# DLRM tower: index and bottom-row reloads split on the sync queue, with index-buffer reuse gated by a Pool-side semaphore

A Trainium2 kernel in raw Bass, reviewed for correctness before it was run.

## The reference

~~~python
import numpy as np
import jax
import jax.numpy as jnp
def _softmax(x, axis=-1):
    return jax.nn.softmax(x, axis=axis)
def _gelu(x):
    return jax.nn.gelu(x, approximate=True)
def _silu(x):
    return jax.nn.silu(x)
def _sigmoid(x):
    return jax.nn.sigmoid(x)
def _layernorm(x, axis=-1, eps=1e-05):
    m = jnp.mean(x, axis=axis, keepdims=True)
    v = jnp.var(x, axis=axis, keepdims=True)
    return (x - m) / jnp.sqrt(v + eps)
def _scatter_add(tgt, idx, src, axis=0):
    return tgt.at[idx].add(src)
def _segment_sum(src, seg, n):
    return jax.ops.segment_sum(src, seg, n)
kernel_name = 'mk_dlrm_tower_d1_rec_r8_5e6451'
def setup_inputs(seed: int=0):
    np.random.seed(seed)
    _w = jnp.asarray
    def _rec_inputs():
        import jax
        import jax.numpy as jnp
        _tk = jax.random.key(seed)
        ids = jnp.stack([jax.random.randint(jax.random.fold_in(_tk, 200 + f), (2048,), 0, v, jnp.int32) for f, v in enumerate([1000, 12500, 12500, 125000, 1000, 12500, 1250, 1000, 12500, 1000, 1250, 1250, 12500, 12500, 1250, 12500, 1000, 1000, 12500, 1250, 1000, 1000, 1250, 1250, 1250, 1000])], axis=1)
        tbl_0 = 0.05 * jax.random.normal(jax.random.fold_in(_tk, 500 + 0), (1000, 128), jnp.float32)
        tbl_1 = 0.05 * jax.random.normal(jax.random.fold_in(_tk, 500 + 1), (12500, 128), jnp.float32)
        tbl_2 = 0.05 * jax.random.normal(jax.random.fold_in(_tk, 500 + 2), (12500, 128), jnp.float32)
        tbl_3 = 0.05 * jax.random.normal(jax.random.fold_in(_tk, 500 + 3), (125000, 128), jnp.float32)
        tbl_4 = 0.05 * jax.random.normal(jax.random.fold_in(_tk, 500 + 4), (1000, 128), jnp.float32)
        tbl_5 = 0.05 * jax.random.normal(jax.random.fold_in(_tk, 500 + 5), (12500, 128), jnp.float32)
        tbl_6 = 0.05 * jax.random.normal(jax.random.fold_in(_tk, 500 + 6), (1250, 128), jnp.float32)
        tbl_7 = 0.05 * jax.random.normal(jax.random.fold_in(_tk, 500 + 7), (1000, 128), jnp.float32)
        tbl_8 = 0.05 * jax.random.normal(jax.random.fold_in(_tk, 500 + 8), (12500, 128), jnp.float32)
        tbl_9 = 0.05 * jax.random.normal(jax.random.fold_in(_tk, 500 + 9), (1000, 128), jnp.float32)
        tbl_10 = 0.05 * jax.random.normal(jax.random.fold_in(_tk, 500 + 10), (1250, 128), jnp.float32)
        tbl_11 = 0.05 * jax.random.normal(jax.random.fold_in(_tk, 500 + 11), (1250, 128), jnp.float32)
        tbl_12 = 0.05 * jax.random.normal(jax.random.fold_in(_tk, 500 + 12), (12500, 128), jnp.float32)
        tbl_13 = 0.05 * jax.random.normal(jax.random.fold_in(_tk, 500 + 13), (12500, 128), jnp.float32)
        tbl_14 = 0.05 * jax.random.normal(jax.random.fold_in(_tk, 500 + 14), (1250, 128), jnp.float32)
        tbl_15 = 0.05 * jax.random.normal(jax.random.fold_in(_tk, 500 + 15), (12500, 128), jnp.float32)
        tbl_16 = 0.05 * jax.random.normal(jax.random.fold_in(_tk, 500 + 16), (1000, 128), jnp.float32)
        tbl_17 = 0.05 * jax.random.normal(jax.random.fold_in(_tk, 500 + 17), (1000, 128), jnp.float32)
        tbl_18 = 0.05 * jax.random.normal(jax.random.fold_in(_tk, 500 + 18), (12500, 128), jnp.float32)
        tbl_19 = 0.05 * jax.random.normal(jax.random.fold_in(_tk, 500 + 19), (1250, 128), jnp.float32)
        tbl_20 = 0.05 * jax.random.normal(jax.random.fold_in(_tk, 500 + 20), (1000, 128), jnp.float32)
        tbl_21 = 0.05 * jax.random.normal(jax.random.fold_in(_tk, 500 + 21), (1000, 128), jnp.float32)
        tbl_22 = 0.05 * jax.random.normal(jax.random.fold_in(_tk, 500 + 22), (1250, 128), jnp.float32)
        tbl_23 = 0.05 * jax.random.normal(jax.random.fold_in(_tk, 500 + 23), (1250, 128), jnp.float32)
        tbl_24 = 0.05 * jax.random.normal(jax.random.fold_in(_tk, 500 + 24), (1250, 128), jnp.float32)
        tbl_25 = 0.05 * jax.random.normal(jax.random.fold_in(_tk, 500 + 25), (1000, 128), jnp.float32)
        _rk = jax.random.fold_in(_tk, 7)
        r_bottom_output = -0.000520686 + 1.00062 * jax.random.normal(jax.random.fold_in(_rk, 101), (2048, 128), jnp.float32)
        W_top1 = 0.0456912 * jax.random.normal(jax.random.fold_in(_tk, 801), (479, 512), jnp.float32)
        W_top2 = 0.0441942 * jax.random.normal(jax.random.fold_in(_tk, 802), (512, 256), jnp.float32)
        W_top3 = 0.0625 * jax.random.normal(jax.random.fold_in(_tk, 803), (256, 1), jnp.float32)
        b_top1 = jnp.zeros((512,), jnp.float32)
        b_top2 = jnp.zeros((256,), jnp.float32)
        return (r_bottom_output, ids, tbl_0, tbl_1, tbl_2, tbl_3, tbl_4, tbl_5, tbl_6, tbl_7, tbl_8, tbl_9, tbl_10, tbl_11, tbl_12, tbl_13, tbl_14, tbl_15, tbl_16, tbl_17, tbl_18, tbl_19, tbl_20, tbl_21, tbl_22, tbl_23, tbl_24, tbl_25, W_top1, b_top1, W_top2, b_top2, W_top3)
    r_bottom_output, ids, tbl_0, tbl_1, tbl_2, tbl_3, tbl_4, tbl_5, tbl_6, tbl_7, tbl_8, tbl_9, tbl_10, tbl_11, tbl_12, tbl_13, tbl_14, tbl_15, tbl_16, tbl_17, tbl_18, tbl_19, tbl_20, tbl_21, tbl_22, tbl_23, tbl_24, tbl_25, W_top1, b_top1, W_top2, b_top2, W_top3 = _rec_inputs()
    def _L0_rec_setup():
        import jax, jax.numpy as jnp
        import numpy as np
        NUM_FEATURES = 27
        _TRIU_I, _TRIU_J = np.triu_indices(NUM_FEATURES, k=1)
        key = jax.random.key(seed)
        k1, k2 = jax.random.split(key)
        bottom_output = jax.random.normal(k1, (2048, 128), dtype=jnp.float32)
        embeddings = jax.random.normal(k2, (2048, 26, 128), dtype=jnp.float32)
        return {'bottom_output': bottom_output, 'embeddings': embeddings}
    _L0_rec_all = _L0_rec_setup()
    _L0_rec_in = {k: v for k, v in _L0_rec_all.items() if k in ()}
    del _L0_rec_all
    return {'r_bottom_output': r_bottom_output, 'ids': ids, 'tbl_0': tbl_0, 'tbl_1': tbl_1, 'tbl_2': tbl_2, 'tbl_3': tbl_3, 'tbl_4': tbl_4, 'tbl_5': tbl_5, 'tbl_6': tbl_6, 'tbl_7': tbl_7, 'tbl_8': tbl_8, 'tbl_9': tbl_9, 'tbl_10': tbl_10, 'tbl_11': tbl_11, 'tbl_12': tbl_12, 'tbl_13': tbl_13, 'tbl_14': tbl_14, 'tbl_15': tbl_15, 'tbl_16': tbl_16, 'tbl_17': tbl_17, 'tbl_18': tbl_18, 'tbl_19': tbl_19, 'tbl_20': tbl_20, 'tbl_21': tbl_21, 'tbl_22': tbl_22, 'tbl_23': tbl_23, 'tbl_24': tbl_24, 'tbl_25': tbl_25, 'W_top1': W_top1, 'b_top1': b_top1, 'W_top2': W_top2, 'b_top2': b_top2, 'W_top3': W_top3}
def reference(r_bottom_output, ids, tbl_0, tbl_1, tbl_2, tbl_3, tbl_4, tbl_5, tbl_6, tbl_7, tbl_8, tbl_9, tbl_10, tbl_11, tbl_12, tbl_13, tbl_14, tbl_15, tbl_16, tbl_17, tbl_18, tbl_19, tbl_20, tbl_21, tbl_22, tbl_23, tbl_24, tbl_25, W_top1, b_top1, W_top2, b_top2, W_top3):
    import jax
    import jax.numpy as jnp
    def _L0_rec_ref(bottom_output, embeddings):
        import jax, jax.numpy as jnp
        import numpy as np
        NUM_FEATURES = 27
        _TRIU_I, _TRIU_J = np.triu_indices(NUM_FEATURES, k=1)
        all_emb = jnp.concatenate([bottom_output[:, None, :], embeddings], axis=1)
        gram = jnp.einsum('bfd,bgd->bfg', all_emb, all_emb)
        return gram[:, _TRIU_I, _TRIU_J]
    e = jnp.stack([tbl_0[ids[:, 0]], tbl_1[ids[:, 1]], tbl_2[ids[:, 2]], tbl_3[ids[:, 3]], tbl_4[ids[:, 4]], tbl_5[ids[:, 5]], tbl_6[ids[:, 6]], tbl_7[ids[:, 7]], tbl_8[ids[:, 8]], tbl_9[ids[:, 9]], tbl_10[ids[:, 10]], tbl_11[ids[:, 11]], tbl_12[ids[:, 12]], tbl_13[ids[:, 13]], tbl_14[ids[:, 14]], tbl_15[ids[:, 15]], tbl_16[ids[:, 16]], tbl_17[ids[:, 17]], tbl_18[ids[:, 18]], tbl_19[ids[:, 19]], tbl_20[ids[:, 20]], tbl_21[ids[:, 21]], tbl_22[ids[:, 22]], tbl_23[ids[:, 23]], tbl_24[ids[:, 24]], tbl_25[ids[:, 25]]], axis=1)
    z = _L0_rec_ref(r_bottom_output, e)
    z = z.reshape(z.shape[0], -1)
    h = jnp.concatenate([z, r_bottom_output], axis=1)
    h = jnp.maximum(h @ W_top1 + b_top1, 0.0)
    h = jnp.maximum(h @ W_top2 + b_top2, 0.0)
    y = h @ W_top3
    return y
_drawn_inputs = setup_inputs
def setup_inputs(seed=0):
    import zlib
    import numpy as np
    out = dict(_drawn_inputs(seed))
    spreads = {'b_top1': (0.0, 0.1), 'b_top2': (0.0, 0.1)}
    factors = {}
    for name, (base, spread) in spreads.items():
        noise = np.random.default_rng([zlib.crc32(name.encode()), seed]).standard_normal(out[name].shape)
        drawn = base * np.exp(spread * noise) if base else spread * noise
        out[name] = jnp.asarray(drawn.astype(out[name].dtype))
    for name, factor in factors.items():
        out[name] = (out[name] * factor).astype(out[name].dtype)
    return out
~~~

## The kernel before

This version passed the check below.

~~~python
import concourse.bass as bass
from concourse import mybir
from contextlib import ExitStack
def dlrm_tower(nc, bottom, ids, tables, w1, b1, w2, b2, w3, out):
    fp32 = mybir.dt.float32
    i32 = mybir.dt.int32
    ALU = mybir.AluOpType
    ACT = mybir.ActivationFunctionType
    B, D = bottom.shape
    NT = len(tables)
    F = NT + 1
    P = 128
    TILES = B // P
    PAIRS = TILES // 2
    GF = 4
    GROUPS = (F + GF - 1) // GF
    FP = GROUPS * GF
    H = F // 2
    W = F + H
    Q = 32
    KT = 3
    KP = F * H // KT
    N1, N2 = w1.shape[1], w2.shape[1]
    C1, C2 = N1 // P, N2 // P
    NP = 2 * P
    RB = 4
    A, V = "scalar", "vector"
    GROUP_BY = [A, A, V, A, A, V, A]
    USES = [(("group", k, g), GROUP_BY[g]) for k in range(2) for g in range(GROUPS)]
    USES += [(("z", 0), V), (("z", 1), V), (("h1", 0), A), (("h1", 1), A), (("h2",), A), (("y",), V)]
    NAMES = [name for name, _ in USES]
    BY = [by for _, by in USES]
    PER = {by: BY.count(by) for by in (A, V)}
    assert len(GROUP_BY) == GROUPS and len(USES) % RB == 0 and C1 == 4 and C2 * NP == 512
    ctx = ExitStack()
    with ctx:
        def sb(name, shape, dt):
            return ctx.enter_context(nc.sbuf_tensor(name, shape, dt))
        def sem(name):
            return ctx.enter_context(nc.semaphore(name))
        ident = sb("ident", [P, P], fp32)
        idx = sb("idx", [P, 2, NT], i32)
        e = sb("e", [P, 2, FP, D], fp32)
        eT = sb("eT", [P, 2, P, FP], fp32)
        rT = sb("rT", [P, NP], fp32)
        z = sb("z", [P, 2, Q, W], fp32)
        zc = sb("zc", [P, 2, F * H], fp32)
        zT = sb("zT", [KP, KT, NP], fp32)
        w1z = sb("w1z", [KP, KT, N1], fp32)
        w1r = sb("w1r", [D, N1], fp32)
        w2s = sb("w2s", [P, C1, N2], fp32)
        w3s = sb("w3s", [P, C2], fp32)
        b1s = sb("b1s", [P, C1], fp32)
        b2s = sb("b2s", [P, C2], fp32)
        h1 = sb("h1", [P, C1, NP], fp32)
        h2 = sb("h2", [P, C2, NP], fp32)
        y = sb("y", [1, B], fp32)
        ring = [ctx.enter_context(nc.psum_tensor(f"ring{i}", [P, 512], fp32)) for i in range(RB)]
        gram = [ctx.enter_context(nc.psum_tensor(f"gram{i}", [P, Q, 32], fp32)) for i in range(2)]
        s_ident0 = sem("ident_cleared")
        s_ident = sem("ident_ready")
        s_gclear = sem("gram_cleared")
        s_w = sem("weights_loaded")
        s_idx = [sem(f"idx_loaded{k}") for k in range(2)]
        s_r = [sem(f"bottom_loaded{k}") for k in range(2)]
        s_g = [[sem(f"gathered{k}_{g}") for g in range(GROUPS)] for k in range(2)]
        s_tr = sem("group_transposed")
        s_emptied = {A: sem("emptied_by_scalar"), V: sem("emptied_by_vector")}
        s_gram = sem("gram_done")
        s_z = sem("z_ready")
        s_zc = sem("pairs_packed")
        s_zp = sem("z_transposed")
        s_h1p = sem("h1_summed")
        s_h2p = sem("h2_summed")
        s_yp = sem("y_summed")
        s_out = sem("out_stored")
        s_tile_turn = sem("tile_turn")
        s_group_turn = sem("group_turn")
        def slots(g):
            return range(GF * g, min(GF * (g + 1), F))
        def bank(name):
            return ring[NAMES.index(name) % RB]
        def emptied(i, use):
            by = BY[use]
            return i * PER[by] + (PER[by] + BY[:use + 1].count(by))
        def wait_copied(engine, i, *names):
            for by in (A, V):
                last = max((n for n in map(NAMES.index, names) if BY[n] == by), default=None)
                if last is not None:
                    engine.wait_ge(s_emptied[by], emptied(i, last))
        def z_pairs(k):
            flat = z[:, k, :, :].rearrange("p f w -> p (f w)")
            skew = flat[:, 0:(Q * W) // (W + 1) * (W + 1)].rearrange("p (f w) -> p f w", w=W + 1)
            return skew[:, 0:F, 1:H + 1]
        def copy_group(engine_copy, k, g):
            n = len(slots(g))
            src = bank(("group", k, g))[:, 0:n * P].rearrange("p (f b) -> p b f", f=n)
            return engine_copy(eT[:, k, :, GF * g:GF * g + n], src)
        ids_t = ids.rearrange("(t p) f -> t p f", p=P)
        bottom_t = bottom.rearrange("(t p) d -> t p d", p=P)
        block = ctx.enter_context(nc.Block())
        @block.sync
        def _(sp):
            def loads(t, k):
                sp.dma_start(idx[:, k, :], ids_t[t]).then_inc(s_idx[k], 16)
                sp.dma_start(e[:, k, 0, :], bottom_t[t]).then_inc(s_r[k], 16)
            for k in range(2):
                loads(k, k)
            sp.dma_start(w1z[:], w1[0:KT * KP, :].rearrange("(m p) n -> p m n", p=KP)).then_inc(s_w, 16)
            sp.dma_start(w1r[:], w1[KT * KP:KT * KP + D, :]).then_inc(s_w, 16)
            sp.dma_start(w2s[:], w2.rearrange("(c p) n -> p c n", p=P)).then_inc(s_w, 16)
            with nc.allow_non_contiguous_dma(reason="small vectors"):
                sp.dma_start(w3s[:], w3.rearrange("(c p) o -> p (c o)", p=P)).then_inc(s_w, 16)
                sp.dma_start(b1s[:], b1.rearrange("(c p) -> p c", p=P)).then_inc(s_w, 16)
                sp.dma_start(b2s[:], b2.rearrange("(c p) -> p c", p=P)).then_inc(s_w, 16)
            with sp.Fori(1, PAIRS) as i:
                for k in range(2):
                    for g in range(GROUPS):
                        sp.wait_ge(s_g[k][g], i * (16 * len([s for s in slots(g) if s])))
                    sp.wait_ge(s_tr, (i - 1) * (2 * GROUPS) + k * GROUPS + 1)
                    sp.sem_inc(s_tile_turn, 1)
                    loads(i * 2 + k, k)
            wait_copied(sp, PAIRS - 1, ("y",))
            sp.dma_start(out.rearrange("b o -> o b"), y[:]).then_inc(s_out, 16)
            sp.wait_ge(s_out, 16)
        @block.gpsimd
        def _(pool):
            nc.gpsimd.memset(ident[:], 0.0).then_inc(s_ident0, 1)
            pool.wait_ge(s_ident0, 1)
            nc.gpsimd.affine_select(out=ident[:], in_=ident[:], compare_op=ALU.not_equal, fill=1.0,
                                    base=0, pattern=[[-1, P]], channel_multiplier=1).then_inc(s_ident, 1)
            def gathers(i, k, first):
                pool.wait_ge(s_idx[k], i * 16 + 16)
                pool.sem_inc(s_group_turn, 1)
                for g in range(GROUPS):
                    if not first:
                        pool.wait_ge(s_tr, (i - 1) * (2 * GROUPS) + (k * GROUPS + g + 1))
                        pool.sem_inc(s_group_turn, 1)
                    for s in slots(g):
                        if s:
                            nc.gpsimd.indirect_dma_start(
                                out=e[:, k, s, :], out_offset=None, in_=tables[s - 1],
                                in_offset=bass.IndirectOffsetOnAxis(ap=idx[:, k, s - 1:s], axis=0),
                            ).then_inc(s_g[k][g], 16)
            for k in range(2):
                gathers(0, k, True)
            with pool.Fori(1, PAIRS) as i:
                for k in range(2):
                    gathers(i, k, False)
        @block.tensor
        def _(pe):
            def take(i, name):
                n = NAMES.index(name)
                if n < RB:
                    pe.wait_ge(s_emptied[BY[n - RB]], emptied(i - 1, n - RB + len(USES)))
                else:
                    pe.wait_ge(s_emptied[BY[n - RB]], emptied(i, n - RB))
                return bank(name)
            def transposes(i, k):
                pe.wait_ge(s_r[k], i * 16 + 16)
                for g in range(GROUPS):
                    pe.wait_ge(s_g[k][g], (i + 1) * (16 * len([s for s in slots(g) if s])))
                    dst = take(i, ("group", k, g))
                    for n, s in enumerate(slots(g)):
                        last = nc.tensor.transpose(dst[:, n * P:(n + 1) * P], e[:, k, s, :], ident[:])
                    last.then_inc(s_tr, 1)
            def grams(i, k):
                wait_copied(pe, i, *[("group", k, g) for g in range(GROUPS)])
                pe.wait_ge(s_z, i * 2 + (k + 1))
                for q in range(Q):
                    for s in range(4):
                        v = eT[:, k, Q * s + q, 0:F]
                        last = nc.tensor.matmul(gram[k][Q * s:Q * s + F, q, 0:F], v, v, start=True, stop=True,
                                                skip_group_check=True)
                last.then_inc(s_gram, 1)
            def z_transposes(i, k):
                pe.wait_ge(s_zc, i * 2 + (k + 1))
                dst = take(i, ("z", k))
                for m in range(KT):
                    last = nc.tensor.transpose(dst[0:KP, m * P:(m + 1) * P], zc[:, k, m * KP:(m + 1) * KP], ident[:])
                last.then_inc(s_zp, 1)
            def mlp(i):
                wait_copied(pe, i, ("z", 0), ("z", 1))
                for u in range(2):
                    dst = take(i, ("h1", u))
                    for v in range(2):
                        c = 2 * u + v
                        o = dst[:, v * NP:(v + 1) * NP]
                        for m in range(KT):
                            nc.tensor.matmul(o, w1z[:, m, c * P:(c + 1) * P], zT[:, m, :],
                                             start=m == 0, stop=False)
                        last = nc.tensor.matmul(o, w1r[:, c * P:(c + 1) * P], rT[:], start=False, stop=True)
                    last.then_inc(s_h1p, 1)
                dst = take(i, ("h2",))
                wait_copied(pe, i, ("h1", 0), ("h1", 1))
                for v in range(C2):
                    for c in range(C1):
                        last = nc.tensor.matmul(dst[:, v * NP:(v + 1) * NP], w2s[:, c, v * P:(v + 1) * P],
                                                h1[:, c, :], start=c == 0, stop=c == C1 - 1)
                last.then_inc(s_h2p, 1)
                dst = take(i, ("y",))
                wait_copied(pe, i, ("h2",))
                for c in range(C2):
                    last = nc.tensor.matmul(dst[0:1, 0:NP], w3s[:, c:c + 1], h2[:, c, :],
                                            start=c == 0, stop=c == C2 - 1)
                last.then_inc(s_yp, 1)
            pe.wait_ge(s_ident, 1)
            pe.wait_ge(s_w, 16 * 6)
            with pe.Fori(0, PAIRS) as i:
                transposes(i, 0)
                grams(i, 0)
                transposes(i, 1)
                z_transposes(i, 0)
                grams(i, 1)
                z_transposes(i, 1)
                mlp(i)
        def copy_groups(engine, copy, by, i, k):
            engine.wait_ge(s_gram, i * 2 + k)
            for g in range(GROUPS):
                if GROUP_BY[g] == by:
                    engine.wait_ge(s_tr, i * (2 * GROUPS) + (k * GROUPS + g + 1))
                    if g == 0:
                        copy(rT[:, k * P:(k + 1) * P], bank(("group", k, g))[:, 0:P])
                    copy_group(copy, k, g).then_inc(s_emptied[by], 1)
        @block.scalar
        def _(act):
            act.wait_ge(s_w, 16 * 6)
            act.sem_inc(s_emptied[A], PER[A])
            def pack(i, k):
                act.wait_ge(s_z, i * 2 + (k + 3))
                nc.scalar.copy(zc[:, k, :].rearrange("p (f o) -> p f o", f=F), z_pairs(k)).then_inc(s_zc, 1)
            with act.Fori(0, PAIRS) as i:
                copy_groups(act, nc.scalar.copy, A, i, 0)
                pack(i, 0)
                copy_groups(act, nc.scalar.copy, A, i, 1)
                pack(i, 1)
                for u in range(2):
                    act.wait_ge(s_h1p, i * 2 + (u + 1))
                    for v in range(2):
                        c = 2 * u + v
                        last = nc.scalar.activation(h1[:, c, :], bank(("h1", u))[:, v * NP:(v + 1) * NP], ACT.Relu,
                                                    bias=b1s[:, c:c + 1])
                    last.then_inc(s_emptied[A], 1)
                act.wait_ge(s_h2p, i + 1)
                for v in range(C2):
                    last = nc.scalar.activation(h2[:, v, :], bank(("h2",))[:, v * NP:(v + 1) * NP], ACT.Relu,
                                                bias=b2s[:, v:v + 1])
                last.then_inc(s_emptied[A], 1)
        @block.vector
        def _(dve):
            nc.vector.memset(gram[0][:], 0.0)
            nc.vector.memset(gram[1][:], 0.0).then_inc(s_z, 2)
            dve.sem_inc(s_emptied[V], PER[V])
            def gram_rows(i, k):
                dve.wait_ge(s_gram, i * 2 + (k + 1))
                nc.vector.transpose(z[:, k, :, 0:F].rearrange("p f g -> p g f"),
                                    gram[k][:, :, 0:F].rearrange("p q g -> p g q"))
                nc.vector.transpose(z[:, k, :, F:W].rearrange("p f g -> p g f"),
                                    gram[k][:, :, 0:H].rearrange("p q g -> p g q")).then_inc(s_z, 1)
            def copy_pairs(i, k):
                dve.wait_ge(s_zp, i * 2 + (k + 1))
                nc.vector.tensor_copy(zT[:, :, k * P:(k + 1) * P],
                                      bank(("z", k))[0:KP, 0:KT * P].rearrange("p (m b) -> p m b", m=KT),
                                      ).then_inc(s_emptied[V], 1)
            with dve.Fori(0, PAIRS) as i:
                copy_groups(dve, nc.vector.tensor_copy, V, i, 0)
                gram_rows(i, 0)
                copy_groups(dve, nc.vector.tensor_copy, V, i, 1)
                copy_pairs(i, 0)
                gram_rows(i, 1)
                copy_pairs(i, 1)
                dve.wait_ge(s_yp, i + 1)
                nc.vector.tensor_copy(y[:, bass.ds(i * NP, NP)], bank(("y",))[0:1, 0:NP]).then_inc(s_emptied[V], 1)
def kernel(**inputs):
    import numpy as np
    import concourse.bacc as bacc
    from concourse.bass_utils import run_bass_kernel_spmd
    F, H = 27, 13
    place = {pair: n for n, pair in enumerate(zip(*np.triu_indices(F, k=1)))}
    order = [place[tuple(sorted((f, (f + o) % F)))] for f in range(F) for o in range(1, H + 1)]
    w1 = np.asarray(inputs["W_top1"])
    arrays = {"bottom": inputs["r_bottom_output"], "ids": inputs["ids"]}
    for t in range(F - 1):
        arrays[f"table{t}"] = inputs[f"tbl_{t}"]
    arrays |= {"w1": np.concatenate([w1[order], w1[len(order):]]), "b1": inputs["b_top1"],
               "w2": inputs["W_top2"], "b2": inputs["b_top2"], "w3": inputs["W_top3"]}
    arrays = {name: np.ascontiguousarray(a) for name, a in arrays.items()}
    nc = bacc.Bacc("TRN2", target_bir_lowering=False, num_devices=1)
    ap = {name: nc.dram_tensor(name, a.shape, mybir.dt.from_np(a.dtype), kind="ExternalInput").ap()
          for name, a in arrays.items()}
    out = nc.dram_tensor("out", (arrays["bottom"].shape[0], 1), mybir.dt.float32, kind="ExternalOutput").ap()
    dlrm_tower(nc, ap["bottom"], ap["ids"], [ap[f"table{t}"] for t in range(F - 1)],
               ap["w1"], ap["b1"], ap["w2"], ap["b2"], ap["w3"], out)
    r = run_bass_kernel_spmd(nc, [arrays], core_ids=[0])
    return r.results[0]["out"]
~~~

## The change

The change lets the sync queue refill an index tile as soon as the Pool engine has read the old one, instead of waiting for all 26 gathers of that tile to land. The last gather of each tile carries `engine_sem=s_idx_read`, and the sync loop waits on that count before `load_ids`. The bottom-row load becomes a separate step that waits only for the transpose that frees slot 0 of `e`. Both index tiles are also requested first at start-up, so the gathers can begin earlier.

~~~diff
--- before.py
+++ after.py
@@ -61,8 +61,9 @@
         s_ident = sem("ident_ready")
         s_gclear = sem("gram_cleared")
         s_w = sem("weights_loaded")
         s_idx = [sem(f"idx_loaded{k}") for k in range(2)]
+        s_idx_read = sem("idx_read")
         s_r = [sem(f"bottom_loaded{k}") for k in range(2)]
         s_g = [[sem(f"gathered{k}_{g}") for g in range(GROUPS)] for k in range(2)]
         s_tr = sem("group_transposed")
         s_emptied = {A: sem("emptied_by_scalar"), V: sem("emptied_by_vector")}
@@ -100,13 +101,16 @@
         bottom_t = bottom.rearrange("(t p) d -> t p d", p=P)
         block = ctx.enter_context(nc.Block())
         @block.sync
         def _(sp):
-            def loads(t, k):
+            def load_ids(t, k):
                 sp.dma_start(idx[:, k, :], ids_t[t]).then_inc(s_idx[k], 16)
+            def load_bottom(t, k):
                 sp.dma_start(e[:, k, 0, :], bottom_t[t]).then_inc(s_r[k], 16)
             for k in range(2):
-                loads(k, k)
+                load_ids(k, k)
+            for k in range(2):
+                load_bottom(k, k)
             sp.dma_start(w1z[:], w1[0:KT * KP, :].rearrange("(m p) n -> p m n", p=KP)).then_inc(s_w, 16)
             sp.dma_start(w1r[:], w1[KT * KP:KT * KP + D, :]).then_inc(s_w, 16)
             sp.dma_start(w2s[:], w2.rearrange("(c p) n -> p c n", p=P)).then_inc(s_w, 16)
             with nc.allow_non_contiguous_dma(reason="small vectors"):
@@ -114,13 +118,14 @@
                 sp.dma_start(b1s[:], b1.rearrange("(c p) -> p c", p=P)).then_inc(s_w, 16)
                 sp.dma_start(b2s[:], b2.rearrange("(c p) -> p c", p=P)).then_inc(s_w, 16)
             with sp.Fori(1, PAIRS) as i:
                 for k in range(2):
-                    for g in range(GROUPS):
-                        sp.wait_ge(s_g[k][g], i * (16 * len([s for s in slots(g) if s])))
-                    sp.wait_ge(s_tr, (i - 1) * (2 * GROUPS) + k * GROUPS + 1)
+                    sp.wait_ge(s_idx_read, i * 2 + (k - 1))
                     sp.sem_inc(s_tile_turn, 1)
-                    loads(i * 2 + k, k)
+                    load_ids(i * 2 + k, k)
+                    sp.wait_ge(s_tr, (i - 1) * (2 * GROUPS) + (k * GROUPS + 1))
+                    sp.sem_inc(s_tile_turn, 1)
+                    load_bottom(i * 2 + k, k)
             wait_copied(sp, PAIRS - 1, ("y",))
             sp.dma_start(out.rearrange("b o -> o b"), y[:]).then_inc(s_out, 16)
             sp.wait_ge(s_out, 16)
         @block.gpsimd
@@ -140,8 +145,9 @@
                         if s:
                             nc.gpsimd.indirect_dma_start(
                                 out=e[:, k, s, :], out_offset=None, in_=tables[s - 1],
                                 in_offset=bass.IndirectOffsetOnAxis(ap=idx[:, k, s - 1:s], axis=0),
+                                engine_sem=s_idx_read if s == F - 1 else None,
                             ).then_inc(s_g[k][g], 16)
             for k in range(2):
                 gathers(0, k, True)
             with pool.Fori(1, PAIRS) as i:
~~~

## The check

The check is the build for the chip, then a run in the instruction-level simulator with its race detector on. The run must end, and the outputs must be finite and agree with the reference within bounds. The ways it can end:

A. it passes
B. a data race: two accesses to the same memory (SBUF, PSUM or DRAM) that nothing orders, a PSUM bank conflict among them
C. a semaphore race: a wait that different increments can meet, or an increment or clear that is not ordered with a wait and can change what the wait sees
D. deadlock or hang: instructions wait on each other for ever, whether the build finds the cycle, the simulator stops, or the run times out
E. NaN or inf turns up in an output or on the way
F. wrong values: finite, but they differ from the reference by more than the check allows
G. a read of memory that was never written or still holds another tile's data, or an access out of bounds
H. the build refuses the kernel: no space, an operand or instruction that the hardware rules do not allow, or a check of the builder such as low-precision accumulation
I. the chip stops the program with an error

## The review, before the run

The sizes are B=2048, TILES=16, PAIRS=8, F=27 and GROUPS=7. Sync and Pool each treat pair 0 before their loops, then run i=1..7.

**`idx[:, k, :]`, the changed buffer.** It is written by `load_ids` and read by the 26 gathers of `gathers(i, k)`. Read after write is unchanged: `pool.wait_ge(s_idx[k], i * 16 + 16)`. Write after read now rests on `sp.wait_ge(s_idx_read, i * 2 + (k - 1))`.
- There is one increment per tile, since `s == F - 1` is s=26, which lies in `slots(6)` = 24..26 and is not skipped by `if s`.
- Tile order on Pool is (0,0), (0,1), (1,0), and so on, so `gathers(i-1, k)` brings the count to 2(i-1)+k+1 = 2i+k-1.
- For i=1 the waits are 1 and 2; for i=2 they are 3 and 4; for i=7 they are 13 and 14. Each names exactly the last reader of that half, assuming `engine_sem` adds 1.
- The constant is -1 for k=0, but i starts at 1, so the wait value is never below 1.

Only gather 26 signals, so gathers 1..25 must have finished reading by then. The Trainium skill's GPSIMD Engine Reference says each Q7 core takes Pool instructions in order, and that an instruction completes when all eight cores are done. Completion of the last gather therefore covers the earlier ones. The kernel already relies on one trailing increment elsewhere, as in `last.then_inc(s_tr, 1)`.

**Least trusted place.** The meaning of `engine_sem` is not visible in the code. It must fire after Pool has read the offsets, and the race detector must attribute the offset read to Pool rather than to the DMA that lands later. The skill's DMA: Bandwidth & Descriptors says that for gpsimd DMAs the Q7 cores compute the descriptors, so the index is consumed before the data moves. An increment on the engine instruction's completion is then sufficient. If the detector keeps the index read open until `s_g` fires, the next `load_ids` races.

**`e[:, k, 0, :]`.** `load_bottom` waits for `s_tr >= (i-1)*14 + 7k + 1`, which is group 0 of (i-1, k), the only reader of slot 0. PE waited on `s_r[k]` before that transpose, so write after write is ordered too. The dropped `s_g` waits did not protect this slot.

**Gathered slots of `e`.** Pool still waits `(i - 1) * (2 * GROUPS) + (k * GROUPS + g + 1)` on `s_tr` per group. PE passed `s_g[k][g]` first, so the old gather has landed and has been read.

**Semaphores.**
- `s_idx[k]`: the next load follows `s_idx_read`, which follows Pool's wait for the previous load. One transfer per semaphore is in flight.
- `s_r[k]`: the next load follows `s_tr`, which follows PE's wait. One transfer is in flight.
- `s_g[k][g]`: the next gathers follow `s_tr`, which follows PE's wait. Sync was only a second waiter.
- `s_idx_read`: incremented by one in-order engine, so Pool running ahead cannot satisfy a threshold with the wrong increment.
- `s_tile_turn`: never waited on, so two increments per half are harmless.

**Deadlock.** Sync needs the first transpose group of (i-1,0) before it loads ids for (i,1). That group needs gathers and a bottom load from the previous trip. `gathers(i, 1)` waits for those ids, while PE can finish (i-1,0) and (i-1,1) without them. No cycle exists.

**Rest.** Start-up only reorders four loads, each with its own semaphore. PSUM, shapes, dtypes, weights and arithmetic are untouched. Every gather still writes its slot before PE reads it.

**Builder.** The gather now carries a Pool increment besides its DMA increment of 16. A refusal of that pair or of the argument is possible, but passing `None` for the other gathers fits an optional argument.

A 0.72, B 0.13, C 0.04, D 0.02, E 0.01, F 0.01, G 0.01, H 0.05, I 0.01

Forecast: A

## The result

The version failed with a data race.

~~~text
RaceCondition: Single-core race (core 0)
WRITE(idx) without proper synchronization with prior op READ(idx) that updates gathered0_0 to 16, but this WRITE only waited on gathered0_0 >= 0. The current op is SDMA packets on HWDGE queue of SP (qSPDynamicHW) engines 0,1,2,3,4,5,6,7,8,9,10,11,12,13,14,15 (#10 on engine 0).
Prior Instruction I-125 :  PL DMACopy out=[dt.float32@e_set+128:[[7168, 128], [1, 128]]] in=[dt.float32@table0_set:[[128, 1000], [1, 128]], dt.int32@idx_set:[[52, 128], [1, 1]], R[Pool_last_index_123]] queue=qPoolDynamic mode=Copy oob_is_err=True cce_op=AluOpType.bypass single_packet=False ant_dge_precooked=False  update:S[gathered0_0]+=16
Current Instruction I-77 :  SP DMACopy out=[dt.int32@idx_set:[[52, 128], [1, 26]], R64[SP_bcreg0_lo:SP_bcreg0_hi]] in=[dt.int32@ids_set:R[SP_tmp_75][[26, 128], [1, 26]], R64[SP_bcreg0_lo:SP_bcreg0_hi]] queue=qSPDynamicHW mode=Copy oob_is_err=True cce_op=AluOpType.bypass single_packet=False ant_dge_precooked=True  update:S[idx_loaded0]+=16
~~~

## The repair

A later version passed the same check. Against the failing version:

~~~diff
--- before.py
+++ after.py
@@ -62,7 +62,6 @@
         s_gclear = sem("gram_cleared")
         s_w = sem("weights_loaded")
         s_idx = [sem(f"idx_loaded{k}") for k in range(2)]
-        s_idx_read = sem("idx_read")
         s_r = [sem(f"bottom_loaded{k}") for k in range(2)]
         s_g = [[sem(f"gathered{k}_{g}") for g in range(GROUPS)] for k in range(2)]
         s_tr = sem("group_transposed")
@@ -119,11 +118,9 @@
                 sp.dma_start(b2s[:], b2.rearrange("(c p) -> p c", p=P)).then_inc(s_w, 16)
             with sp.Fori(1, PAIRS) as i:
                 for k in range(2):
-                    sp.wait_ge(s_idx_read, i * 2 + (k - 1))
+                    sp.wait_ge(s_tr, (i - 1) * (2 * GROUPS) + (k + 1) * GROUPS)
                     sp.sem_inc(s_tile_turn, 1)
                     load_ids(i * 2 + k, k)
-                    sp.wait_ge(s_tr, (i - 1) * (2 * GROUPS) + (k * GROUPS + 1))
-                    sp.sem_inc(s_tile_turn, 1)
                     load_bottom(i * 2 + k, k)
             wait_copied(sp, PAIRS - 1, ("y",))
             sp.dma_start(out.rearrange("b o -> o b"), y[:]).then_inc(s_out, 16)
@@ -146,7 +143,6 @@
                             nc.gpsimd.indirect_dma_start(
                                 out=e[:, k, s, :], out_offset=None, in_=tables[s - 1],
                                 in_offset=bass.IndirectOffsetOnAxis(ap=idx[:, k, s - 1:s], axis=0),
-                                engine_sem=s_idx_read if s == F - 1 else None,
                             ).then_inc(s_g[k][g], 16)
             for k in range(2):
                 gathers(0, k, True)
~~~

## Which parts matter

Each of these was run through the same check:

- only the part of the repair at lines 122 to 126 (from `sp.wait_ge(s_idx_read, i * 2 + (k - 1))`) of the failing version: passed the check
- only the part of the repair at lines 149 to 149 (from `engine_sem=s_idx_read if s == F - 1 else None,`) of the failing version: deadlocked ("DeadlockException: Deadlock detected! / simulate(): machine quiescent with 8 timeline(s) still parked — deadlock: /   core 0 I-1000: parked on DeviceAcquire { device: Engine { engine: Activation, component: WAIT_STAGE }, role: OTHER, parts: DeviceParts { mask: 65535, mode: 0 } }")

## Why

**What the tool compares.** The prior operation I-125 reads `idx` and writes `e` at offset 128 from `table0`. That is the gather for s=1, k=0. It "updates gathered0_0 to 16", the first increment of `s_g[0][0]`, so it belongs to tile (0,0).

The current operation I-77 is a `load_ids` into the k=0 half: `idx_set` carries no offset, where k=1 would start at element 26. Its source address is held in a register, which fits the loop body. Ten loads precede the sync loop (two of ids, two of bottom rows, six of weights). "#10 on engine 0", counted from zero, therefore fits the first load of trip i=1, k=0.

**How the `>= 0` arises.** At i=1, k=0, the first wait in the sync loop is `sp.wait_ge(s_idx_read, i * 2 + (k - 1))`, which is `>= 1`. That increment comes from `engine_sem=s_idx_read if s == F - 1 else None`, so only from the gather with s=26.

It reports Pool's progress. Pool has not waited on any `s_g` in `gathers(0, 0, True)`, so it passes on no knowledge of gather completions. Sync has not waited on `gathered0_0` before this point either.

I-125 itself was issued with `engine_sem=None`, and its printed update is only "S[gathered0_0]+=16". The checker asks for that semaphore before `idx` may be overwritten, and sync holds 0 of it.

**What used to order it.** The deleted loop had `sp.wait_ge(s_g[k][g], i * (16 * len([s for s in slots(g) if s])))` ahead of `loads`. For g=0, slots 1 to 3 gather, so the wait at i=1 was for 48, which includes I-125's 16. The old wait on `s_tr` also stood ahead of `loads` and, through PE's wait on `s_g`, covered group 0 of the same tile, I-125 included. The new code's wait on `s_tr` stands after `load_ids`, too late for this write, and covers only group 0 of that tile.

**What repairs it.** The part at lines 122 to 126 passes alone. It puts `sp.wait_ge(s_tr, (i - 1) * (2 * GROUPS) + (k + 1) * GROUPS)` before both loads. At i=1 that is 7 for k=0 and 14 for k=1, the seventh group of tile (0,k).

PE passed `pe.wait_ge(s_g[k][g], ...)` for every g before raising that count. So all 26 gathers have completed before `idx` is overwritten. The same wait covers group 0, so `load_bottom` stays ordered. This is a real ordering through completion semaphores, and it cures the fault.

Removing `engine_sem` is not part of the cure. Done alone it deadlocked: sync still waits for `s_idx_read >= 1`, and no instruction increments it any more. With the wait replaced, the remaining increments reach nobody. Deleting the semaphore's declaration is tidying. So is dropping the second `s_tile_turn` increment, which nothing waits on.

**What stays open.** The named reader carried no `engine_sem` of its own. The runs do not show whether the checker would accept one on every gather. Nor do they show whether it charges the offset read to the DMA until its semaphore fires, or refuses Pool program order between gathers. Putting the old `s_g` waits back before `load_ids` in the split version is not run.

## On a chip

It may be that only the checker objects, but nothing shown measures it or says when `engine_sem` fires. The Trainium skill's DMA: Bandwidth & Descriptors says that Q7 cores compute the descriptors of a gpsimd DMA, which suggests that the offsets are consumed before the data moves. If the last gather's `engine_sem` fired before an earlier gather's offsets had been read, that gather could fetch rows for the next tile's ids.

## The review in hindsight

The review named the right buffer and the right weak point, then chose A. It wrote that "If the detector keeps the index read open until `s_g` fires, the next `load_ids` races", and gave B only 0.13.

The forecast rests on two steps, and the runs do not show which of them the checker refused. One is "An increment on the engine instruction's completion is then sufficient." It turns an inference about the hardware into a claim about ordering that no line of code backs. The other is "Completion of the last gather therefore covers the earlier ones", an inference from the order of Pool's instructions; in the run the last gather's signal did not count for the first. The comparison with `last.then_inc(s_tr, 1)` does not help, because that increment comes from PE instructions and not from queued DMAs.

The code showed the gap before any run. Twenty-five of the 26 gathers get `None`, so their only signal is `.then_inc(s_g[k][g], 16)`. The diff deletes sync's own waits on `s_g` and moves its wait on `s_tr` behind the index reload. The review was right that the `s_g` waits had not protected slot 0 of `e`, and that for the semaphore `s_g` itself sync was "only a second waiter"; it did not weigh that for `idx` they were the waits that covered all 26 gathers.

Its counts for `s_idx_read`, its `load_bottom` check and its finding of no cycle were not contradicted by the run.

## What to carry to other kernels

When a change replaces a wait on a DMA's completion semaphore with an earlier signal, list every operand of that DMA, the offset table of an indirect DMA included. For each one, find what orders the next writer after this very DMA, such as a chain from the semaphore that it raises, and for its output the next reader as well. Here a signal on the last gather from the issuing engine did not count for the first gather. A wait on a consumer that had itself waited for all the gathers did.
